# A change to a kernel

A Trainium2 kernel in Tile for eight cores. Each change is traced through the code before it is run; then its result is given, and at the end why.

## The reference

~~~python
import numpy as np
import jax
import jax.numpy as jnp
def _softmax(x, axis=-1):
    return jax.nn.softmax(x, axis=axis)
def _gelu(x):
    return jax.nn.gelu(x, approximate=True)
def _silu(x):
    return jax.nn.silu(x)
def _sigmoid(x):
    return jax.nn.sigmoid(x)
def _layernorm(x, axis=-1, eps=1e-05):
    m = jnp.mean(x, axis=axis, keepdims=True)
    v = jnp.var(x, axis=axis, keepdims=True)
    return (x - m) / jnp.sqrt(v + eps)
def _scatter_add(tgt, idx, src, axis=0):
    return tgt.at[idx].add(src)
def _segment_sum(src, seg, n):
    return jax.ops.segment_sum(src, seg, n)
kernel_name = 'mk_xattn_seq_d1_seqx_r2_d6ad87'
def setup_float32(seed: int=0):
    np.random.seed(seed)
    _w = jnp.asarray
    def _rec_inputs():
        import jax
        import jax.numpy as jnp
        _rk = jax.random.key(0)
        x = -0.000719 + 1.001 * jax.random.normal(jax.random.fold_in(_rk, 1), (4, 2048, 640), jnp.float32)
        _lenS = 2048 - jax.random.randint(jax.random.fold_in(_rk, 7), (4,), 0, max(1, 2048 // 4) + 1, jnp.int32)
        _lenS2 = 77 - jax.random.randint(jax.random.fold_in(_rk, 8), (4,), 0, max(1, 77 // 4) + 1, jnp.int32)
        _ctx_2048P = jax.random.normal(jax.random.fold_in(_rk, 11), (4, 16, 1024), jnp.float32)
        _ctx_2048c = jax.random.dirichlet(jax.random.fold_in(_rk, 511), 0.3 * jnp.ones((16,), jnp.float32), (4, 77))
        _ctx_2048t = jnp.einsum('bsk,bkd->bsd', _ctx_2048c, _ctx_2048P)
        _ctx_2048t = _ctx_2048t * jax.lax.rsqrt(jnp.mean(jnp.square(_ctx_2048t)) + 1e-12) * 0.953939
        ctx_2048 = 0.00257118 + 0.99863 * (_ctx_2048t + 0.3 * jax.random.normal(jax.random.fold_in(_rk, 611), (4, 77, 1024), jnp.float32))
        fside_S_0 = jax.random.uniform(jax.random.fold_in(_rk, 12), (2048,), jnp.float32, 0.0, 0.999706)
        return (x, ctx_2048, fside_S_0)
    x, ctx_2048, fside_S_0 = _rec_inputs()
    def _L0_xattn_setup():
        import jax, jax.numpy as jnp
        import numpy as np
        HEADS = 20
        NUM_TOKENS = 4
        IP_SCALE = 1.0
        SEM_SCALE = 0.5
        RESCALE = 1.0
        EPS = 1e-12
        def _l2norm(x, axis=-1):
            n = jnp.sqrt(jnp.sum(x * x, axis=axis, keepdims=True))
            return x / jnp.maximum(n, EPS)
        key = jax.random.key(0)
        ks = jax.random.split(key, 10)
        B, S, C = (2, 512, 640)
        T, E = (81, 1024)
        inp = {'hidden_states': jax.random.normal(ks[0], (B, S, C), jnp.float32), 'encoder_hidden_states': jax.random.normal(ks[1], (B, T, E), jnp.float32), 'spatial_mask': jax.random.uniform(ks[2], (S,), jnp.float32), 'W_q': jax.random.normal(ks[3], (C, C), jnp.float32) * C ** (-0.5), 'W_k': jax.random.normal(ks[4], (E, C), jnp.float32) * E ** (-0.5), 'W_v': jax.random.normal(ks[5], (E, C), jnp.float32) * E ** (-0.5), 'W_k_ip': jax.random.normal(ks[6], (E, C), jnp.float32) * E ** (-0.5), 'W_v_ip': jax.random.normal(ks[7], (E, C), jnp.float32) * E ** (-0.5), 'W_out': jax.random.normal(ks[8], (C, C), jnp.float32) * C ** (-0.5), 'b_out': jnp.zeros((C,), jnp.float32)}
        return inp
    _L0_xattn_all = _L0_xattn_setup()
    _L0_xattn_in = {k: v for k, v in _L0_xattn_all.items() if k in ('W_q', 'W_k', 'W_v', 'W_k_ip', 'W_v_ip', 'W_out', 'b_out')}
    del _L0_xattn_all
    return {'x': x, 'ctx_2048': ctx_2048, 'fside_S_0': fside_S_0, 'L0_xattn_W_q': _L0_xattn_in['W_q'], 'L0_xattn_W_k': _L0_xattn_in['W_k'], 'L0_xattn_W_v': _L0_xattn_in['W_v'], 'L0_xattn_W_k_ip': _L0_xattn_in['W_k_ip'], 'L0_xattn_W_v_ip': _L0_xattn_in['W_v_ip'], 'L0_xattn_W_out': _L0_xattn_in['W_out'], 'L0_xattn_b_out': _L0_xattn_in['b_out']}
def reference_float32(x, ctx_2048, fside_S_0, L0_xattn_W_q, L0_xattn_W_k, L0_xattn_W_v, L0_xattn_W_k_ip, L0_xattn_W_v_ip, L0_xattn_W_out, L0_xattn_b_out):
    import jax
    import jax.numpy as jnp
    def _L0_xattn_ref(hidden_states, encoder_hidden_states, spatial_mask, W_q, W_k, W_v, W_k_ip, W_v_ip, W_out, b_out):
        import jax, jax.numpy as jnp
        import numpy as np
        HEADS = 20
        NUM_TOKENS = 4
        IP_SCALE = 1.0
        SEM_SCALE = 0.5
        RESCALE = 1.0
        EPS = 1e-12
        def _l2norm(x, axis=-1):
            n = jnp.sqrt(jnp.sum(x * x, axis=axis, keepdims=True))
            return x / jnp.maximum(n, EPS)
        B, S, C = hidden_states.shape
        H = HEADS
        Dh = C // H
        attn_scale = Dh ** (-0.5)
        residual = hidden_states
        text_ehs = encoder_hidden_states[:, :-NUM_TOKENS]
        ip_ehs = encoder_hidden_states[:, -NUM_TOKENS:]
        def heads(x):
            return x.reshape(B, -1, H, Dh).transpose(0, 2, 1, 3)
        q = heads(hidden_states @ W_q)
        k_t = heads(text_ehs @ W_k)
        v_t = heads(text_ehs @ W_v)
        scores_t = jnp.einsum('bhsd,bhtd->bhst', q, k_t) * attn_scale
        probs_t = jax.nn.softmax(scores_t, axis=-1)
        text_out = jnp.einsum('bhst,bhtd->bhsd', probs_t, v_t)
        text_out = text_out.transpose(0, 2, 1, 3).reshape(B, S, C)
        k_ip = heads(ip_ehs @ W_k_ip)
        v_ip = heads(ip_ehs @ W_v_ip)
        attn_scores = jnp.einsum('bhsd,bhnd->bhsn', q, k_ip) * attn_scale
        qsem = jnp.einsum('bhst,bte->bhse', probs_t, text_ehs)
        qsem = _l2norm(qsem)
        ip_n = _l2norm(ip_ehs)
        sem = jnp.einsum('bhse,bne->bhsn', qsem, ip_n)
        sem = jax.lax.stop_gradient(sem)
        fused = attn_scores + SEM_SCALE * sem
        probs_ip = jax.nn.softmax(fused, axis=-1)
        probs_ip = probs_ip * spatial_mask[None, None, :, None]
        ip_out = jnp.einsum('bhsn,bhnd->bhsd', probs_ip, v_ip)
        ip_out = ip_out.transpose(0, 2, 1, 3).reshape(B, S, C)
        out = text_out + IP_SCALE * ip_out
        out = out @ W_out + b_out
        out = out + residual
        return out / RESCALE
    x = _L0_xattn_ref(x, ctx_2048, fside_S_0, L0_xattn_W_q, L0_xattn_W_k, L0_xattn_W_v, L0_xattn_W_k_ip, L0_xattn_W_v_ip, L0_xattn_W_out, L0_xattn_b_out)
    return x
_drawn_inputs = setup_float32
def setup_float32(seed=0):
    import zlib
    import numpy as np
    out = dict(_drawn_inputs(seed))
    spreads = {'L0_xattn_b_out': (0.0, 0.1)}
    factors = {}
    for name, (base, spread) in spreads.items():
        noise = np.random.default_rng([zlib.crc32(name.encode()), seed]).standard_normal(out[name].shape)
        drawn = base * np.exp(spread * noise) if base else spread * noise
        out[name] = jnp.asarray(drawn.astype(out[name].dtype))
    for name, factor in factors.items():
        out[name] = (out[name] * factor).astype(out[name].dtype)
    return out
def setup_inputs():
    return {k: jnp.asarray(v).astype(jnp.bfloat16) for k, v in setup_float32(0).items()}
def reference(**inputs):
    out = reference_float32(**{k: v.astype(jnp.float32) for k, v in inputs.items()})
    return jax.tree.map(lambda v: v.astype(jnp.bfloat16), out)
~~~

## The kernel

This version passes the check below.

~~~python
from contextlib import ExitStack
import numpy as np
import concourse.bass as bass
from concourse import mybir
from concourse.kernels.custom_comms import collective as chip_collective
from concourse.libnrt import PhysicalAddress, get_dma_mask_from_physical, logical_to_physical_core_id
BF = mybir.dt.bfloat16
F32 = mybir.dt.float32
ALU = mybir.AluOpType
ACTF = mybir.ActivationFunctionType
AX = mybir.AxisListType
H, D, C, E, T, NIP = 20, 32, 640, 1024, 73, 4
CT = T + NIP
G = 5
EPS2 = 1e-24
LNS = 2.0 ** 18
SCALE = 32 ** -0.5
ROWS = 1024
GX = T + 5
KV = GX + NIP
CHUNKS = [(0, 256), (256, 256), (512, 256), (768, 256)]
NMAX = 256
NEB = 3
Z_LO, Z_HI, Q_HI = 0.5, 2.0 ** 15, 2.0 ** 45
def input_shard_spec():
    ab = ("core_a", "core_b")
    return {
        "x": (ab, "hbm", None),
        "ctx_2048": (ab, None, None),
        "fside_S_0": ("hbm",),
    }
def kernel(tc, ins, outs):
    nc = tc.nc
    out = outs[0]
    x = ins["x"].rearrange("a s c -> (a s) c")
    ctx = ins["ctx_2048"].rearrange("a t e -> (a t) e")
    mask = ins["fside_S_0"]
    wq_d, wk_d, wv_d = ins["L0_xattn_W_q"], ins["L0_xattn_W_k"], ins["L0_xattn_W_v"]
    wki_d, wvi_d = ins["L0_xattn_W_k_ip"], ins["L0_xattn_W_v_ip"]
    wo_d, bo_d = ins["L0_xattn_W_out"], ins["L0_xattn_b_out"]
    NT = ROWS // 128
    of = out.rearrange("b s c -> (b s) c").rearrange("(r t p) c -> p r t c", r=8, p=128)
    with (
        tc.sbuf_pool(name="const", bufs=1) as cp,
        tc.sbuf_pool(name="work", bufs=2) as wp,
        tc.psum_pool(name="ps", bufs=2) as pp,
    ):
        early = ExitStack()
        ep = early.enter_context(tc.sbuf_pool(name="early", bufs=1, side="right"))
        nc.scalar.preload_act_table_set("natural_log_exp_and_others")
        xn = cp.tile([128, NT, C], BF, name="xn")
        xv = x.rearrange("(t p) c -> p t c", p=128)
        ctxn = cp.tile([CT, E], BF, name="ctxn")
        wq = cp.tile([128, 5, C], BF, name="wq")
        wk = ep.tile([128, 8, C], BF, name="wk")
        wki = ep.tile([128, 8, C], BF, name="wki")
        wv = ep.tile([128, 8, C], BF, name="wv")
        wvi = ep.tile([128, 8, C], BF, name="wvi")
        wo = cp.tile([128, 5, C], BF, name="wo")
        bb = cp.tile([128, C], BF, name="bb")
        mk = cp.tile([NT, 128], BF, name="mk")
        def wview(w):
            return w.rearrange("(k p) c -> p k c", p=128)
        T0 = CHUNKS[0][1] // 128
        XT = [(c0 // 128, (c0 + n) // 128) for c0, n in CHUNKS]
        def load_x(i):
            nc.sync.dma_start(out=xn[:, XT[i][0] : XT[i][1]], in_=xv[:, XT[i][0] : XT[i][1]])
        load_x(0)
        nc.sync.dma_start(out=ctxn[:], in_=ctx)
        nc.sync.dma_start(out=wq[:], in_=wview(wq_d))
        nc.sync.dma_start(out=wk[:, 0:4], in_=wview(wk_d)[:, 0:4])
        nc.sync.dma_start(out=wk[:, 4:8], in_=wview(wk_d)[:, 4:8])
        load_x(1)
        nc.sync.dma_start(out=mk[:], in_=mask[:].rearrange("(t p) -> t p", p=128))
        nc.sync.dma_start(out=wki[:], in_=wview(wki_d))
        load_x(2)
        nc.sync.dma_start(out=wv[:], in_=wview(wv_d))
        nc.sync.dma_start(out=wvi[:], in_=wview(wvi_d))
        for i in range(3, len(CHUNKS)):
            load_x(i)
        nc.sync.dma_start(out=wo[:], in_=wview(wo_d))
        nc.sync.dma_start(out=bb[:], in_=bo_d[:].unsqueeze(0).broadcast_to([128, C]))
        wu = cp.tile([128, 512], BF, name="wu")
        nc.vector.memset(wu[:], 0.0)
        def select(t, pattern, base, fill, op, mult=1):
            nc.gpsimd.affine_select(out=t, in_=t, pattern=pattern, compare_op=op, fill=fill, base=base, channel_multiplier=mult)
        ident = cp.tile([128, 128], BF, name="ident")
        nc.gpsimd.memset(ident[:], 0.0)
        select(ident[:], [[-1, 128]], 0, 1.0, ALU.not_equal)
        ones = cp.tile([128, T], BF, name="ones")
        nc.gpsimd.memset(ones[:], 1.0)
        pick = cp.tile([GX, 6], BF, name="pick")
        nc.gpsimd.memset(pick[:], 0.0)
        select(pick[:], [[-1, 6]], -72, 1.0, ALU.not_equal)
        nc.gpsimd.memset(pick[:, 0:1], 1.0)
        select(pick[:, 0:1], [[0, 1]], 72, 0.0, ALU.is_ge, mult=-1)
        eb = [cp.tile([128, H, NMAX], BF, name=f"eb{i}") for i in range(NEB)]
        two_ones = float(np.frombuffer(np.uint32(0x3F803F80).tobytes(), np.float32)[0])
        def ones_rows(e_):
            for g in range(G):
                nc.gpsimd.memset(e_[64:128, 4 * g : 4 * g + 4].bitcast(F32), two_ones)
        ones_rows(eb[0])
        hm = cp.tile([80, H, D], BF, name="hm")
        nc.gpsimd.memset(hm[:], 1.0)
        select(hm[:], [[-4, H], [0, D]], 0, 0.0, ALU.is_ge)
        select(hm[:], [[4, H], [0, D]], 3, 0.0, ALU.is_ge, mult=-1)
        for e_ in eb[1:]:
            ones_rows(e_)
        selrb = cp.tile([128, H, D], BF, name="selrb")
        nc.gpsimd.memset(selrb[:], 0.0)
        select(selrb[:], [[-1, H], [0, D]], -80, 1.0, ALU.not_equal)
        selrz = cp.tile([128, H, D], BF, name="selrz")
        nc.gpsimd.memset(selrz[:], 0.0)
        select(selrz[:], [[-1, H], [0, D]], 0, 1.0, ALU.not_equal)
        mkf = cp.tile([128, NT], F32, name="mkf")
        pas = [cp.tile([128, NMAX // 128, 128], BF, name=f"pa{i}") for i in range(2)]
        rzbs = [cp.tile([128, NMAX // 128, 128], BF, name=f"rzb{i}") for i in range(2)]
        for p_ in pas + rzbs:
            nc.gpsimd.memset(p_[:], 0.0)
        selm = cp.tile([128, G, T], BF, name="selm")
        nc.gpsimd.memset(selm[:], 0.0)
        for j in range(4):
            select(selm[:], [[-1, G], [0, T]], -32 * j, 1.0, ALU.not_equal)
        negm = cp.tile([128, 2, 4, 32], BF, name="negm")
        nc.gpsimd.memset(negm[:], 0.0)
        nhalf = cp.tile([128, 2 * H], F32, name="nhalf")
        nc.gpsimd.memset(nhalf[:], -0.5)
        zst = cp.tile([128, 3, len(CHUNKS)], F32, name="zst")
        safe = cp.tile([128, 4], F32, name="safe")
        safes = cp.tile([128, 8], F32, name="safes")
        onef = cp.tile([128, 1], F32, name="onef")
        nc.gpsimd.memset(onef[:], 1.0)
        bad = cp.tile([1, 1], mybir.dt.int32, name="bad")
        cT = cp.tile([128, 8, CT], BF, name="cT")
        cTv = ep.tile([128, 8, KV], BF, name="cTv")
        cTi = ep.tile([128, 8, KV], BF, name="cTi")
        nc.gpsimd.memset(cTv[:], 0.0)
        nc.gpsimd.memset(cTi[:], 0.0)
        repl = cp.tile([KV, H, NIP], BF, name="repl")
        nc.gpsimd.memset(repl[:], 0.0)
        select(repl[:], [[0, H], [-1, NIP]], -GX, 1.0, ALU.not_equal)
        cip2 = cp.tile([128, 8, NIP], BF, name="cip2")
        gx = cp.tile([128, GX], BF, name="gx")
        nc.vector.memset(gx[:], 0.0)
        nip = cp.tile([T, NIP], F32, name="nip")
        kT = cp.tile([128, G, T], BF, name="kT")
        kib = cp.tile([128, G, 4, NIP], BF, name="kib")
        vsb = cp.tile([128, C], BF, name="vsb")
        nc.vector.memset(vsb[:], 0.0)
        vall = cp.tile([KV, C], BF, name="vall")
        vib = cp.tile([128, H, D], BF, name="vib")
        nc.vector.memset(vib[:], 0.0)
        def mbank(dt=F32, n=512):
            return pp.tile([128, n], dt, name="mb", tag="m", bufs=3)
        def ctx_unit():
            pst = pp.tile([128, 8, 80], BF, name="pst", tag="m", bufs=3)
            for k in range(8):
                nc.tensor.transpose(pst[:, k, 0:CT], ctxn[:, 128 * k : 128 * k + 128], ident[0:CT, 0:CT])
            nc.vector.tensor_copy(out=cT[:], in_=pst[:, :, 0:CT])
            nc.vector.tensor_tensor(out=cip2[:], in0=cT[:, :, T:CT], in1=cT[:, :, T:CT], op=ALU.mult)
        def gram_unit():
            psg = mbank()
            for k in range(8):
                nc.tensor.matmul(psg[0:T, 0:CT], cT[:, k, 0:T], cT[:, k, :], start=(k == 0), stop=(k == 7))
            psn = mbank()
            for k in range(8):
                nc.tensor.matmul(psn[0:T, 0:NIP], ones[:, 0:T], cip2[:, k, :], start=(k == 0), stop=(k == 7))
            nc.vector.tensor_scalar(out=nip[:], in0=psn[0:T, 0:NIP], scalar1=EPS2, scalar2=None, op0=ALU.max)
            nc.scalar.activation(out=nip[:], in_=nip[:], func=ACTF.Ln, scale=LNS)
            nc.scalar.activation(out=nip[:], in_=nip[:], func=ACTF.Exp, scale=-0.5)
            nc.vector.tensor_copy(out=gx[0:T, 0:T], in_=psg[0:T, 0:T])
            nc.vector.scalar_tensor_tensor(out=gx[0:T, T:CT], in0=psg[0:T, T:CT], scalar=0.5 * LNS, in1=nip[:], op0=ALU.mult, op1=ALU.mult)
            nc.vector.memset(gx[0:T, CT:GX], 1.0)
        def k_unit():
            ps = mbank()
            for k in range(8):
                for g in range(G):
                    nc.tensor.matmul(ps[:, T * g : T * g + T], wk[:, k, 128 * g : 128 * g + 128], cT[:, k, 0:T], start=(k == 0 and g == 0), stop=(k == 7), skip_group_check=True)
            nc.vector.tensor_scalar(out=kT[:].rearrange("p g t -> p (g t)"), in0=ps[:, 0 : G * T], scalar1=SCALE, scalar2=None, op0=ALU.mult)
        def mask_unit():
            ps = mbank(BF)
            nc.tensor.transpose(ps[:, 0:NT], mk[:], ident[0:NT, 0:NT])
            nc.vector.tensor_copy(out=mkf[:], in_=ps[:, 0:NT])
        def ki_unit():
            nc.gpsimd.tensor_copy(out=cTv[:, :, 0:T], in_=cT[:, :, 0:T])
            nc.gpsimd.tensor_copy(out=cTi[:, :, GX:KV], in_=cT[:, :, T:CT])
            nc.vector.memset(kib[:], 0.0)
            ps = mbank()
            for g in range(G):
                for k in range(8):
                    nc.tensor.matmul(ps[:, 4 * g : 4 * g + 4], wki[:, k, 128 * g : 128 * g + 128], cT[:, k, T:CT], start=(k == 0), stop=(k == 7))
            psv = ps[:, 0 : 4 * G].rearrange("p (g n) -> p g n", n=NIP)
            for j in range(4):
                nc.vector.tensor_scalar(out=kib[32 * j : 32 * j + 32, :, j, :], in0=psv[32 * j : 32 * j + 32], scalar1=SCALE, scalar2=None, op0=ALU.mult)
        def v_unit(hf):
            cs = slice(320 * hf, 320 * hf + 320)
            ps2 = mbank()
            for k in range(8):
                nc.tensor.matmul(ps2[0:KV, 0:320], cTv[:, k], wv[:, k, cs], start=(k == 0), stop=False)
            for k in range(8):
                nc.tensor.matmul(ps2[0:KV, 0:320], cTi[:, k], wvi[:, k, cs], start=False, stop=(k == 7))
            nc.scalar.copy(out=vsb[0:T, cs], in_=ps2[0:T, 0:320])
            nc.vector.tensor_copy(out=vall[:, cs], in_=ps2[0:KV, 0:320])
        def vi_unit(hf):
            cs = slice(320 * hf, 320 * hf + 320)
            ps2 = mbank()
            nc.tensor.matmul(ps2[0:80, 0:320], repl[:].rearrange("p h n -> p (h n)"), vall[:, cs], start=True, stop=True)
            nc.vector.tensor_tensor(
                out=vib[0:80, 10 * hf : 10 * hf + 10],
                in0=ps2[0:80, 0:320].rearrange("p (h d) -> p h d", d=D),
                in1=hm[:, 10 * hf : 10 * hf + 10],
                op=ALU.mult,
            )
        def flag_unit():
            nc.vector.tensor_reduce(out=safe[:, 0:1], in_=zst[:, 0], axis=AX.X, op=ALU.min)
            nc.vector.tensor_reduce(out=safe[:, 1:2], in_=zst[:, 1], axis=AX.X, op=ALU.max)
            nc.vector.tensor_reduce(out=safe[:, 2:3], in_=zst[:, 2], axis=AX.X, op=ALU.max)
            nc.vector.tensor_scalar(out=safe[:, 0:1], in0=safe[:, 0:1], scalar1=Z_LO, scalar2=None, op0=ALU.is_ge)
            nc.vector.scalar_tensor_tensor(out=safe[:, 0:1], in0=safe[:, 1:2], scalar=Z_HI, in1=safe[:, 0:1], op0=ALU.is_le, op1=ALU.mult)
            nc.vector.scalar_tensor_tensor(out=safe[:, 3:4], in0=safe[:, 2:3], scalar=Q_HI, in1=safe[:, 0:1], op0=ALU.is_le, op1=ALU.mult)
        def flag_send():
            cc = late_s["cc"]
            cc.remote_dma_broadcast_einops(safes[:], safe[:, 3:4], remote_sem=cc.sems[NT], repeat="R p f -> S p (R f)")
        def flag_recv():
            cc = late_s["cc"]
            cc.wait_inc(cc.sems[NT], 16, acquire=[safes[:]])
            ps = mbank()
            nc.tensor.matmul(ps[0:1, 0:8], onef[:], safes[:], start=True, stop=True)
            tot = wp.tile([1, 1], F32, name="tot", bufs=1)
            nc.vector.tensor_reduce(out=tot[:], in_=ps[0:1, 0:8], axis=AX.X, op=ALU.add)
            nc.vector.tensor_scalar(out=bad[:], in0=tot[:], scalar1=1024.0, scalar2=None, op0=ALU.not_equal)
        NCH = len(CHUNKS)
        S = [dict() for _ in range(NCH)]
        def x_unit(ci, c):
            t0, n = CHUNKS[ci]
            if c == 0:
                S[ci]["xT"] = wp.tile([128, 5, NMAX], BF, name="xT", bufs=1)
                S[ci]["qT"] = wp.tile([128, 5, NMAX], BF, name="qT")
            xT = S[ci]["xT"]
            ps = mbank(BF)
            for t in range(n // 128):
                nc.tensor.transpose(ps[:, 128 * t : 128 * t + 128], xn[:, t0 // 128 + t, 128 * c : 128 * c + 128], ident[:])
            if ci == 0 and c % 2:
                nc.vector.tensor_copy(out=xT[:, c, 0:n], in_=ps[:, 0:n])
            else:
                nc.scalar.copy(out=xT[:, c, 0:n], in_=ps[:, 0:n])
        def q_unit(ci, g):
            t0, n = CHUNKS[ci]
            ps = mbank()
            for k in range(5):
                nc.tensor.matmul(ps[:, 0:n], wq[:, k, 128 * g : 128 * g + 128], S[ci]["xT"][:, k, 0:n], start=(k == 0), stop=(k == 4))
            nc.scalar.copy(out=S[ci]["qT"][:, g, 0:n], in_=ps[:, 0:n])
        def e_score(ci, g):
            t0, n = CHUNKS[ci]
            tiles = [pp.tile([128, 512], F32, name="pss", tag="sg", bufs=4) for _ in range(4)]
            for j in range(4):
                r = slice(32 * j, 32 * j + 32)
                nc.tensor.matmul(tiles[j][0:T, 0:n], kT[r, g], S[ci]["qT"][r, g, 0:n], start=True, stop=True)
            for j in range(4):
                nc.scalar.activation(out=eb[ci % NEB][0:T, 4 * g + j, 0:n], in_=tiles[j][0:T, 0:n], func=ACTF.Exp)
        def e_gram(ci, g):
            t0, n = CHUNKS[ci]
            e = eb[ci % NEB]
            w = wp.tile([GX, 4, NMAX], BF, name="w", bufs=2)
            S[ci]["w", g] = w
            for j in range(4):
                h = 4 * g + j
                pg = pp.tile([128, 512], F32, name="pge", tag="sg", bufs=4)
                nc.tensor.matmul(pg[0:GX, 0:n], gx[:], e[:, h, 0:n], start=True, stop=True)
                nc.vector.tensor_tensor(out=w[:, j, 0:n], in0=pg[0:GX, 0:n], in1=e[0:GX, h, 0:n], op=ALU.mult)
        def e_pick(ci, g):
            t0, n = CHUNKS[ci]
            tt = n // 128
            if g == 0:
                S[ci]["pw"] = pp.tile([128, 512], F32, name="pw", tag="wo", bufs=1)
            pwv = S[ci]["pw"][:, 0 : tt * 120].rearrange("p (t h s) -> p t h s", t=tt, h=H)
            w = S[ci].pop(("w", g))
            for j in range(4):
                for t in range(tt):
                    nc.tensor.matmul(pwv[:, t, 4 * g + j], w[:, j, 128 * t : 128 * t + 128], pick[:], start=True, stop=True)
        def ip_pool_units(ci):
            t0, n = CHUNKS[ci]
            tt = n // 128
            tt0 = t0 // 128
            th = tt * H
            d = {}
            bc = [128, th, NIP]
            def sm(name, *shape):
                return wp.tile([128, 4 * H, *shape], F32, name=name)[:, 0:th]
            def th2(a):
                return a.rearrange("p (t h) -> p t h", h=H)
            fast = ci == NCH - 1
            gp = nc.vector if fast else nc.gpsimd
            def c1():
                d["ws"] = ws = wp.tile([128, 4 * H, 6], F32, name="ws")
                nc.scalar.copy(out=ws[:, 0:th], in_=S[ci]["pw"][:, 0 : th * 6].rearrange("p (m s) -> p m s", s=6))
                d["q"], d["ec"], d["z"] = ws[:, 0:th, 0], ws[:, 0:th, 1:5], ws[:, 0:th, 5]
                d["z2"] = sm("z2")
                if fast:
                    gp.scalar_tensor_tensor(out=d["z2"], in0=d["z"], scalar=EPS2, in1=d["z"], op0=ALU.mult, op1=ALU.mult)
                else:
                    nc.scalar.activation(out=d["z2"], in_=d["z"], func=ACTF.Square, scale=EPS2 ** 0.5)
                nc.vector.tensor_tensor(out=d["z2"], in0=d["z2"], in1=d["q"], op=ALU.max)
                psi = mbank()
                for t in range(tt):
                    for g in range(G):
                        nc.tensor.matmul(
                            psi[:, 80 * t + 16 * g : 80 * t + 16 * g + 16],
                            S[ci]["qT"][:, g, 128 * t : 128 * t + 128],
                            kib[:, g].rearrange("p j n -> p (j n)"),
                            start=True, stop=True,
                        )
                d["fi"] = sm("fi", NIP)
                nc.scalar.copy(out=d["fi"], in_=psi[:, 0 : th * NIP].rearrange("p (m n) -> p m n", n=NIP))
            def c2():
                nc.scalar.activation(out=d["z2"], in_=d["z2"], func=ACTF.Ln, scale=LNS)
                nc.scalar.activation(out=d["z2"], in_=d["z2"], func=ACTF.Exp, scale=-0.5)
                d["fv"] = fv = sm("fu", NIP)
                gp.tensor_tensor(out=fv, in0=d["ec"], in1=d["z2"].unsqueeze(2).to_broadcast(bc), op=ALU.mult)
                gp.tensor_tensor(out=fv, in0=d["fi"], in1=fv, op=ALU.add)
                d["lz"] = sm("lz")
                nc.scalar.activation(out=d["lz"], in_=d["z"], func=ACTF.Ln)
                rz = rzbs[ci % 2]
                d["rz"] = rz
                nc.scalar.activation(out=rz[:, 0:tt, 0:H], in_=th2(d["lz"]), func=ACTF.Exp, scale=-1.0)
            def c3():
                pz = mbank(BF)
                for t in range(tt):
                    nc.tensor.transpose(pz[:, 128 * t : 128 * t + 128], d["rz"][:, t], ident[:])
                rzs = wp.tile([128, NMAX], BF, name="rzs")
                nc.scalar.copy(out=rzs[:, 0:n], in_=pz[:, 0:n])
                S[ci]["rzs"] = rzs
                S[ci]["rb"] = wp.tile([128, G, NMAX], BF, name="rball")
            def c4():
                fv = d["fv"]
                d["m2"], d["rs"] = sm("m2", 2), sm("rs")
                nc.vector.tensor_reduce(out=d["rs"], in_=fv, axis=AX.X, op=ALU.max)
                gp.tensor_tensor(out=fv, in0=fv, in1=d["rs"].unsqueeze(2).to_broadcast(bc), op=ALU.subtract)
            def c5():
                fv, rs, m2 = d["fv"], d["rs"], d["m2"]
                nc.scalar.activation(out=fv, in_=fv, func=ACTF.Exp)
                if fast:
                    gp.tensor_reduce(out=rs, in_=fv, axis=AX.X, op=ALU.add)
                else:
                    gp.tensor_tensor(out=m2, in0=fv[:, :, 0:2], in1=fv[:, :, 2:4], op=ALU.add)
                    gp.tensor_tensor(out=rs, in0=m2[:, :, 0], in1=m2[:, :, 1], op=ALU.add)
            def c6():
                rs = d["rs"]
                nc.scalar.activation(out=rs, in_=rs, func=ACTF.Ln)
                gp.tensor_tensor(out=rs, in0=d["lz"], in1=rs, op=ALU.subtract)
            def c7():
                fv, rs = d["fv"], d["rs"]
                nc.scalar.activation(out=rs, in_=rs, func=ACTF.Exp)
                gp.tensor_tensor(
                    out=th2(rs), in0=th2(rs),
                    in1=mkf[:, tt0 : tt0 + tt].unsqueeze(2).to_broadcast([128, tt, H]), op=ALU.mult)
                d["pa"] = pa = pas[ci % 2]
                gp.tensor_tensor(
                    out=pa[:, 0:tt, 0:80].rearrange("p t (h n) -> p t h n", n=NIP),
                    in0=fv.rearrange("p (t h) n -> p t h n", h=H),
                    in1=th2(rs).unsqueeze(3).to_broadcast([128, tt, H, NIP]),
                    op=ALU.mult)
            def c8():
                pt_ = mbank(BF)
                for t in range(tt):
                    nc.tensor.transpose(pt_[:, 128 * t : 128 * t + 128], d["pa"][:, t], ident[:])
                pt = wp.tile([128, NMAX], BF, name="pt")
                nc.scalar.copy(out=pt[:, 0:n], in_=pt_[:, 0:n])
                S[ci]["pt"] = pt
            def cz():
                ws = d["ws"]
                nc.vector.tensor_reduce(out=zst[:, 0, ci : ci + 1], in_=ws[:, 0:th, 5], axis=AX.X, op=ALU.min)
                nc.vector.tensor_reduce(out=zst[:, 1, ci : ci + 1], in_=ws[:, 0:th, 5], axis=AX.X, op=ALU.max)
                nc.vector.tensor_reduce(out=zst[:, 2, ci : ci + 1], in_=ws[:, 0:th, 0], axis=AX.X, op=ALU.max)
            return [c1, c2, c3, c4, c5, c6, c7, c8, cz]
        def r_unit(ci, g):
            t0, n = CHUNKS[ci]
            pr = mbank()
            nc.tensor.matmul(pr[:, 0:n], selrz[:, 4 * g : 4 * g + 4].rearrange("p h d -> p (h d)"), S[ci]["rzs"][:, 0:n], start=True, stop=True)
            nc.scalar.copy(out=S[ci]["rb"][:, g, 0:n], in_=pr[:, 0:n])
        def a_mid_unit(ci, g):
            t0, n = CHUNKS[ci]
            if g == 0:
                S[ci]["aT"] = wp.tile([128, G, NMAX], BF, name="aT")
            pv = mbank()
            nc.tensor.matmul(pv[:, 0:n], vib[:, 4 * g : 4 * g + 4].rearrange("p h d -> p (h d)"), S[ci]["pt"][:, 0:n], start=True, stop=False, skip_group_check=True)
            for j in range(4):
                h = 4 * g + j
                nc.tensor.matmul(pv[32 * j : 32 * j + 32, 0:n], vsb[:, 32 * h : 32 * h + 32], eb[ci % NEB][:, h, 0:n], start=False, stop=(j == 3), skip_group_check=True)
            nc.vector.tensor_tensor(out=S[ci]["aT"][:, g, 0:n], in0=pv[:, 0:n], in1=S[ci]["rb"][:, g, 0:n], op=ALU.mult)
        obs = {}
        def o_unit(ci, t, hf):
            t0, n = CHUNKS[ci]
            ti = t0 // 128 + t
            if hf == 0:
                ob = wp.tile([128, C], BF, name="ob", bufs=4)
                xb = wp.tile([128, C], F32, name="xb", bufs=2)
                nc.gpsimd.tensor_tensor(out=xb[:], in0=xn[:, ti], in1=bb[:], op=ALU.add)
                obs[ti] = ob, xb
            ob, xb = obs[ti]
            ps = mbank()
            cs = slice(320 * hf, 320 * hf + 320)
            aT = S[ci]["aT"]
            for k in range(5):
                nc.tensor.matmul(ps[:, 0:320], aT[:, k, 128 * t : 128 * t + 128], wo[:, k, cs], start=(k == 0), stop=(k == 4))
            nc.vector.tensor_tensor(out=ob[:, cs], in0=ps[:, 0:320], in1=xb[:, cs], op=ALU.add)
            if hf == 1:
                send(ti, ob)
        late_s = {}
        def send(ti, ob):
            everys, cc = late_s["everys"], late_s["cc"]
            ev = everys[ti]
            for arm in tc.SwitchCoreId([mybir.EngineType.Pool, mybir.EngineType.SP], n=256):
                me = arm.logical % 8
                root = arm.logical - me
                dst = logical_to_physical_core_id(root, arm.node_id_4, trn_type="TRN2")
                if me == 0:
                    if ti == 0:
                        cc.wait_entry_barrier(synchronizes=[everys[0][:]])
                    inc = 0
                    for r in range(1, 8):
                        p2 = logical_to_physical_core_id(root + r, arm.node_id_4, trn_type="TRN2")
                        inc += bin(get_dma_mask_from_physical(p2, dst)).count("1")
                    nc.sync.dma_start(out=of[:, 0, ti, :], in_=ob[:])
                    cc.wait_inc(cc.sems[ti], inc, acquire=[ev[:]])
                    nc.sync.dma_start(out=of[:, 1:8, ti, :], in_=ev[:])
                else:
                    pa_ = PhysicalAddress.from_phys(dst, node_id=arm.node_id_4)
                    cc.remote_dma(
                        ev[:, me - 1, :], ob[:], remote_sem=cc.sems[ti], pid=pa_.pnc, routing_id=pa_.rid,
                        dma_engine_mask=get_dma_mask_from_physical(arm.pa.phys, dst),
                    )
        NS = 256
        def exact_chunk(c0, mine):
            t0, tt = c0, NS // 128
            th = tt * H
            e = eb[0]
            xT = wp.tile([128, 5, NMAX], BF, name="xT", bufs=1)
            qT = wp.tile([128, 5, NMAX], BF, name="qT")
            for c in range(5):
                ps = mbank(BF)
                for t in range(tt):
                    nc.tensor.transpose(ps[:, 128 * t : 128 * t + 128], xn[:, t0 // 128 + t, 128 * c : 128 * c + 128], ident[:])
                nc.scalar.copy(out=xT[:, c, 0:NS], in_=ps[:, 0:NS])
            for g in range(G):
                ps = mbank()
                for k in range(5):
                    nc.tensor.matmul(ps[:, 0:NS], wq[:, k, 128 * g : 128 * g + 128], xT[:, k, 0:NS], start=(k == 0), stop=(k == 4))
                nc.scalar.copy(out=qT[:, g, 0:NS], in_=ps[:, 0:NS])
            for t in range(tt):
                for j in range(4):
                    ps = mbank()
                    for g in range(G):
                        nc.tensor.matmul(
                            ps[:, T * g : T * g + T], qT[32 * j : 32 * j + 32, g, 128 * t : 128 * t + 128], kT[32 * j : 32 * j + 32, g],
                            start=True, stop=True)
                    nc.vector.tensor_reduce(
                        out=negm[:, t, j, 0:G], in_=ps[:, 0 : G * T].rearrange("p (g t) -> p g t", t=T),
                        axis=AX.X, op=ALU.max, negate=True)
            ps = mbank(BF)
            for t in range(tt):
                nc.tensor.transpose(ps[:, 128 * t : 128 * t + 128], negm[:, t].rearrange("p j s -> p (j s)"), ident[:])
            mT = wp.tile([128, NS], BF, name="mT", bufs=1)
            nc.vector.tensor_copy(out=mT[:], in_=ps[:, 0:NS])
            pw = pp.tile([128, 512], F32, name="pw", tag="wo", bufs=1)
            pwv = pw[:, 0 : tt * 120].rearrange("p (t h s) -> p t h s", t=tt, h=H)
            for h in range(H):
                g, r = h // 4, slice(32 * (h % 4), 32 * (h % 4) + 32)
                ps = mbank()
                nc.tensor.matmul(ps[0:T, 0:NS], kT[r, g], qT[r, g, 0:NS], start=True, stop=False)
                nc.tensor.matmul(ps[0:T, 0:NS], selm[r, g], mT[r, 0:NS], start=False, stop=True)
                nc.scalar.activation(out=e[0:T, h, 0:NS], in_=ps[0:T, 0:NS], func=ACTF.Exp)
                pg = pp.tile([128, 512], F32, name="pge", tag="sg", bufs=4)
                nc.tensor.matmul(pg[0:GX, 0:NS], gx[:], e[:, h, 0:NS], start=True, stop=True)
                w = wp.tile([GX, 4, NMAX], BF, name="w", bufs=2)[:, 0]
                nc.vector.tensor_tensor(out=w[:, 0:NS], in0=pg[0:GX, 0:NS], in1=e[0:GX, h, 0:NS], op=ALU.mult)
                for t in range(tt):
                    nc.tensor.matmul(pwv[:, t, h], w[:, 128 * t : 128 * t + 128], pick[:], start=True, stop=True)
            ws = wp.tile([128, 4 * H, 6], F32, name="ws")
            nc.scalar.copy(out=ws[:, 0:th], in_=pw[:, 0 : th * 6].rearrange("p (m s) -> p m s", s=6))
            q_, ec, z = ws[:, 0:th, 0], ws[:, 0:th, 1:5], ws[:, 0:th, 5]
            psi = mbank()
            for t in range(tt):
                for g in range(G):
                    nc.tensor.matmul(
                        psi[:, 80 * t + 16 * g : 80 * t + 16 * g + 16], qT[:, g, 128 * t : 128 * t + 128],
                        kib[:, g].rearrange("p j n -> p (j n)"), start=True, stop=True)
            pa = pas[0]
            z2 = wp.tile([128, 4 * H], F32, name="z2")[:, 0:th]
            zm = wp.tile([128, 4 * H], F32, name="zm")[:, 0:th]
            rs = wp.tile([128, 4 * H], F32, name="rs")[:, 0:th]
            fv = wp.tile([128, 4 * H, NIP], F32, name="fu")[:, 0:th]
            bc = [128, th, NIP]
            nc.vector.tensor_tensor(out=z2, in0=z, in1=z, op=ALU.mult)
            nc.vector.scalar_tensor_tensor(out=z2, in0=z2, scalar=EPS2, in1=q_, op0=ALU.mult, op1=ALU.max)
            nc.gpsimd.tensor_tensor(out=z2, in0=z2, in1=nhalf[:, 0:th], op=ALU.pow)
            nc.vector.tensor_scalar(out=z2, in0=z2, scalar1=LNS ** -0.5, scalar2=None, op0=ALU.mult)
            nc.vector.tensor_tensor(
                out=zm.rearrange("p (t h) -> p t h", h=H), in0=z.rearrange("p (t h) -> p t h", h=H),
                in1=mkf[:, t0 // 128 : t0 // 128 + tt].unsqueeze(2).to_broadcast([128, tt, H]), op=ALU.mult)
            nc.vector.reciprocal(out=rs, in_=z)
            nc.vector.tensor_copy(out=pa[:, 0:tt, 80:100], in_=rs.rearrange("p (t h) -> p t h", h=H))
            nc.vector.tensor_tensor(out=fv, in0=ec, in1=z2.unsqueeze(2).to_broadcast(bc), op=ALU.mult)
            nc.vector.tensor_tensor(out=fv, in0=psi[:, 0 : th * NIP].rearrange("p (m n) -> p m n", n=NIP), in1=fv, op=ALU.add)
            nc.vector.tensor_reduce(out=rs, in_=fv, axis=AX.X, op=ALU.max)
            nc.vector.tensor_tensor(out=fv, in0=fv, in1=rs.unsqueeze(2).to_broadcast(bc), op=ALU.subtract)
            nc.scalar.activation(out=fv, in_=fv, func=ACTF.Exp)
            nc.vector.tensor_reduce(out=rs, in_=fv, axis=AX.X, op=ALU.add)
            nc.vector.reciprocal(out=rs, in_=rs)
            nc.vector.tensor_tensor(out=rs, in0=rs, in1=zm, op=ALU.mult)
            nc.vector.tensor_tensor(
                out=pa[:, 0:tt, 0:80].rearrange("p t (h n) -> p t h n", n=NIP), in0=fv.rearrange("p (t h) n -> p t h n", h=H),
                in1=rs.rearrange("p (t h) -> p t h", h=H).unsqueeze(3).to_broadcast([128, tt, H, NIP]), op=ALU.mult)
            pt_ = mbank(BF)
            for t in range(tt):
                nc.tensor.transpose(pt_[:, 128 * t : 128 * t + 128], pa[:, t], ident[:])
            pt = wp.tile([128, NMAX], BF, name="pt")
            nc.scalar.copy(out=pt[:, 0:NS], in_=pt_[:, 0:NS])
            aT = wp.tile([128, G, NMAX], BF, name="aT")
            for g in range(G):
                pr = mbank()
                nc.tensor.matmul(pr[:, 0:NS], selrb[:, 4 * g : 4 * g + 4].rearrange("p h d -> p (h d)"), pt[:, 0:NS], start=True, stop=True)
                pv = mbank()
                nc.tensor.matmul(pv[:, 0:NS], vib[:, 4 * g : 4 * g + 4].rearrange("p h d -> p (h d)"), pt[:, 0:NS], start=True, stop=False, skip_group_check=True)
                for j in range(4):
                    h = 4 * g + j
                    nc.tensor.matmul(pv[32 * j : 32 * j + 32, 0:NS], vsb[:, 32 * h : 32 * h + 32], e[:, h, 0:NS], start=False, stop=(j == 3), skip_group_check=True)
                rb = wp.tile([128, NMAX], BF, name="rb")
                nc.scalar.copy(out=rb[:, 0:NS], in_=pr[:, 0:NS])
                nc.vector.tensor_tensor(out=aT[:, g, 0:NS], in0=pv[:, 0:NS], in1=rb[:, 0:NS], op=ALU.mult)
            for t in range(tt):
                ti = t0 // 128 + t
                ob = wp.tile([128, C], BF, name="ob", bufs=4)
                xb = wp.tile([128, C], F32, name="xb", bufs=2)
                nc.vector.tensor_tensor(out=xb[:], in0=xn[:, ti], in1=bb[:], op=ALU.add)
                for hf in range(2):
                    ps = mbank()
                    cs = slice(320 * hf, 320 * hf + 320)
                    for k in range(5):
                        nc.tensor.matmul(ps[:, 0:320], aT[:, k, 128 * t : 128 * t + 128], wo[:, k, cs], start=(k == 0), stop=(k == 4))
                    nc.vector.tensor_tensor(out=ob[:, cs], in0=ps[:, 0:320], in1=xb[:, cs], op=ALU.add)
                nc.sync.dma_start(out=mine[128 * ti : 128 * ti + 128], in_=ob[:])
        mine_d = nc.dram_tensor("mine_d", [ROWS, C], BF)
        all_d = nc.dram_tensor("all_d", [8 * ROWS, C], BF)
        def exact():
            for c0 in range(0, ROWS, NS):
                exact_chunk(c0, mine_d)
            chip_collective(tc, "AllGather", ALU.bypass, [list(range(8))], [mine_d[:]], [all_d[:]])
            nc.sync.dma_start(out=out.rearrange("b s c -> (b s) c"), in_=all_d[:])
        def P(cost, f, *a):
            return cost, lambda: f(*a)
        CYC = 1 / 1950.0
        def x_fill(ci):
            return [P(CHUNKS[ci][1] * CYC, x_unit, ci, c) for c in range(5)]
        def q_fill(ci):
            return [P(5 * CHUNKS[ci][1] * CYC, q_unit, ci, g) for g in range(G)]
        def a_fill(ci):
            return [P(2 * CHUNKS[ci][1] * CYC + 0.25, a_mid_unit, ci, g) for g in range(G)]
        def r_fill(ci):
            return [P(CHUNKS[ci][1] * CYC, r_unit, ci, g) for g in range(G)]
        def o_fill(ci):
            return [P(5 * 320 * CYC, o_unit, ci, t, hf) for t in range(CHUNKS[ci][1] // 128) for hf in range(2)]
        def weave(chain, work, gap):
            res, work = [], list(work)
            for u in chain:
                res.append(P(0.1, u))
                acc = 0.0
                while work and acc < gap:
                    acc += work[0][0]
                    res.append(work.pop(0))
            return res + work
        ET = mybir.EngineType
        with ExitStack() as late, tc.manual_schedule(engines={ET.PE, ET.Activation, ET.DVE}):
            pwu = mbank()
            for _ in range(7):
                nc.tensor.matmul(pwu[:], wu[:, 0:128], wu[:], start=True, stop=True)
            for c in range(5):
                x_unit(0, c)
            ctx_unit()
            gram_unit()
            for g in range(G):
                q_unit(0, g)
            k_unit()
            def go_late():
                early.close()
                lp = late.enter_context(tc.sbuf_pool(name="late", bufs=1, side="right"))
                late_s["everys"] = everys = [lp.tile([128, 7, C], BF, name=f"every{t}") for t in range(NT)]
                late_s["cc"] = late.enter_context(
                    tc.collective(replica_groups=[list(range(8))], shared_outs=[ev[:] for ev in everys] + [safes[:]], sems=NT + 1))
            fills = []
            for ci in range(NCH):
                fl = x_fill(ci + 1) + q_fill(ci + 1) if ci + 1 < NCH else []
                if ci == 0:
                    fl += [P(0.1, mask_unit), P(1.3, ki_unit)]
                if ci == 1:
                    fl += [P(2.6, v_unit, 0), P(2.6, v_unit, 1), P(0.2, vi_unit, 0), P(0.2, vi_unit, 1), P(0, go_late)]
                if ci >= 2:
                    old = r_fill(ci - 2) + a_fill(ci - 2) + o_fill(ci - 2)
                    fl = [u for pair in zip(fl, old) for u in pair] + old[len(fl):] + fl[len(old):]
                fills.append(fl)
            CHAIN_AT = {1: 0, 2: 1, 3: 2, 4: 3, 5: 4, 6: 5, 7: 6, 9: 7, 8: 8}
            prev = None
            for ci in range(NCH):
                fl = fills[ci]
                ch = ip_pool_units(ci - 1) if ci else None
                total = sum(c for c, _ in fl)
                done = 0.0
                def run(pos):
                    nonlocal done
                    if ch and pos in CHAIN_AT:
                        ch[CHAIN_AT[pos]]()
                    while fl and done + fl[0][0] / 2 <= total * (pos + 1) / 10:
                        c, f = fl.pop(0)
                        f()
                        done += c
                for g in range(G):
                    e_score(ci, g)
                    if prev:
                        e_pick(*prev)
                    prev = ci, g
                    run(2 * g)
                    e_gram(ci, g)
                    run(2 * g + 1)
                for _, f in fl:
                    f()
            e_pick(*prev)
            last = NCH - 1
            held = r_fill(last - 1) + a_fill(last - 1) + o_fill(last - 1)
            for _, f in weave(ip_pool_units(last), held, 0.6):
                f()
            for g in range(G):
                r_unit(last, g)
            flag_unit()
            flag_send()
            for g in range(G):
                a_mid_unit(last, g)
            for t in range(CHUNKS[last][1] // 128):
                for hf in range(2):
                    o_unit(last, t, hf)
            flag_recv()
        rv = nc.values_load(bad[:], min_val=0, max_val=1)
        with tc.If(rv > 0):
            exact()
~~~

## The check

Each version is built for the chip and then run in the instruction-level simulator with its race detector on. The run must end, and the outputs must be finite and agree with the reference within bounds. A version can fail by a data race, a semaphore race, a deadlock, NaN or inf, wrong values, a read of memory that it has not written, or a refusal by the build. The simulator fills memory that was never written with NaN and refuses most reads of bytes that still belong to an earlier tile. Tile gives a tile its slot at its first write; tiles of one tag take their slots in the order in which the code first writes them, while other ready work may be reordered; a deadlock over slots is found when the kernel is built.

## Change 1, to the kernel above

~~~diff
--- before.py
+++ after.py
@@ -231,25 +231,40 @@
             nc.vector.tensor_scalar(out=bad[:], in0=tot[:], scalar1=1024.0, scalar2=None, op0=ALU.not_equal)
         NCH = len(CHUNKS)
         S = [dict() for _ in range(NCH)]
-        def x_unit(ci, c):
-            t0, n = CHUNKS[ci]
-            if c == 0:
+        def x_unit(ci, u):
+            t0, n = CHUNKS[ci]
+            if u == 0:
                 S[ci]["xT"] = wp.tile([128, 5, NMAX], BF, name="xT", bufs=1)
                 S[ci]["qT"] = wp.tile([128, 5, NMAX], BF, name="qT")
-            xT = S[ci]["xT"]
-            ps = mbank(BF)
-            for t in range(n // 128):
-                nc.tensor.transpose(ps[:, 128 * t : 128 * t + 128], xn[:, t0 // 128 + t, 128 * c : 128 * c + 128], ident[:])
-            if ci == 0 and c % 2:
-                nc.vector.tensor_copy(out=xT[:, c, 0:n], in_=ps[:, 0:n])
+            cs = (0, 1, 2) if u == 0 else (3, 4)
+            ps = mbank(BF, 1024)
+            for i, c in enumerate(cs):
+                for t in range(n // 128):
+                    nc.tensor.transpose(ps[:, n * i + 128 * t : n * i + 128 * t + 128], xn[:, t0 // 128 + t, 128 * c : 128 * c + 128], ident[:])
+            dst = S[ci]["xT"][:, cs[0] : cs[-1] + 1, 0:n]
+            src = ps[:, 0 : n * len(cs)].rearrange("p (c n) -> p c n", n=n)
+            if ci == 0 and u:
+                nc.vector.tensor_copy(out=dst, in_=src)
             else:
-                nc.scalar.copy(out=xT[:, c, 0:n], in_=ps[:, 0:n])
+                nc.scalar.copy(out=dst, in_=src)
+        def pair_bank(ci, key, g):
+            if g % 2 == 0:
+                S[ci][key] = mbank()
+            n = CHUNKS[ci][1]
+            return S[ci][key][:, n * (g % 2) : n * (g % 2) + n]
+        def pair_done(ci, key, g):
+            if g % 2 == 0 and g < G - 1:
+                return None
+            n = CHUNKS[ci][1]
+            g0 = g - g % 2
+            return slice(g0, g + 1), S[ci].pop(key)[:, 0 : n * (g - g0 + 1)].rearrange("p (g n) -> p g n", n=n)
         def q_unit(ci, g):
             t0, n = CHUNKS[ci]
-            ps = mbank()
+            ps = pair_bank(ci, "psq", g)
             for k in range(5):
-                nc.tensor.matmul(ps[:, 0:n], wq[:, k, 128 * g : 128 * g + 128], S[ci]["xT"][:, k, 0:n], start=(k == 0), stop=(k == 4))
-            nc.scalar.copy(out=S[ci]["qT"][:, g, 0:n], in_=ps[:, 0:n])
+                nc.tensor.matmul(ps, wq[:, k, 128 * g : 128 * g + 128], S[ci]["xT"][:, k, 0:n], start=(k == 0), stop=(k == 4))
+            if done := pair_done(ci, "psq", g):
+                nc.scalar.copy(out=S[ci]["qT"][:, done[0], 0:n], in_=done[1])
         def e_score(ci, g):
             t0, n = CHUNKS[ci]
             tiles = [pp.tile([128, 512], F32, name="pss", tag="sg", bufs=4) for _ in range(4)]
@@ -375,19 +390,27 @@
             return [c1, c2, c3, c4, c5, c6, c7, c8, cz]
         def r_unit(ci, g):
             t0, n = CHUNKS[ci]
-            pr = mbank()
-            nc.tensor.matmul(pr[:, 0:n], selrz[:, 4 * g : 4 * g + 4].rearrange("p h d -> p (h d)"), S[ci]["rzs"][:, 0:n], start=True, stop=True)
-            nc.scalar.copy(out=S[ci]["rb"][:, g, 0:n], in_=pr[:, 0:n])
-        def a_mid_unit(ci, g):
-            t0, n = CHUNKS[ci]
-            if g == 0:
+            pr = pair_bank(ci, "psr", g)
+            nc.tensor.matmul(pr, selrz[:, 4 * g : 4 * g + 4].rearrange("p h d -> p (h d)"), S[ci]["rzs"][:, 0:n], start=True, stop=True)
+            if done := pair_done(ci, "psr", g):
+                nc.scalar.copy(out=S[ci]["rb"][:, done[0], 0:n], in_=done[1])
+        def a_unit(ci, u):
+            t0, n = CHUNKS[ci]
+            if u == 0:
                 S[ci]["aT"] = wp.tile([128, G, NMAX], BF, name="aT")
+            gs = range(2 * u, min(2 * u + 2, G))
             pv = mbank()
-            nc.tensor.matmul(pv[:, 0:n], vib[:, 4 * g : 4 * g + 4].rearrange("p h d -> p (h d)"), S[ci]["pt"][:, 0:n], start=True, stop=False, skip_group_check=True)
-            for j in range(4):
-                h = 4 * g + j
-                nc.tensor.matmul(pv[32 * j : 32 * j + 32, 0:n], vsb[:, 32 * h : 32 * h + 32], eb[ci % NEB][:, h, 0:n], start=False, stop=(j == 3), skip_group_check=True)
-            nc.vector.tensor_tensor(out=S[ci]["aT"][:, g, 0:n], in0=pv[:, 0:n], in1=S[ci]["rb"][:, g, 0:n], op=ALU.mult)
+            e = eb[ci % NEB]
+            for i, g in enumerate(gs):
+                nc.tensor.matmul(pv[:, n * i : n * i + n], vib[:, 4 * g : 4 * g + 4].rearrange("p h d -> p (h d)"), S[ci]["pt"][:, 0:n], start=True, stop=False, skip_group_check=True)
+            for i, g in enumerate(gs):
+                for j in range(4):
+                    h = 4 * g + j
+                    nc.tensor.matmul(pv[32 * j : 32 * j + 32, n * i : n * i + n], vsb[:, 32 * h : 32 * h + 32], e[:, h, 0:n], start=False, stop=(j == 3), skip_group_check=True)
+            sl = slice(gs[0], gs[-1] + 1)
+            nc.vector.tensor_tensor(
+                out=S[ci]["aT"][:, sl, 0:n], in0=pv[:, 0 : n * len(gs)].rearrange("p (g n) -> p g n", n=n),
+                in1=S[ci]["rb"][:, sl, 0:n], op=ALU.mult)
         obs = {}
         def o_unit(ci, t, hf):
             t0, n = CHUNKS[ci]
@@ -551,13 +574,16 @@
             return cost, lambda: f(*a)
         CYC = 1 / 1950.0
         def x_fill(ci):
-            return [P(CHUNKS[ci][1] * CYC, x_unit, ci, c) for c in range(5)]
+            return [P(2.5 * CHUNKS[ci][1] * CYC + 0.2, x_unit, ci, u) for u in range(2)]
         def q_fill(ci):
             return [P(5 * CHUNKS[ci][1] * CYC, q_unit, ci, g) for g in range(G)]
+        def r_fill(ci):
+            def two(gs):
+                for g in gs:
+                    r_unit(ci, g)
+            return [P(0.4, two, gs) for gs in ((0, 1), (2, 3), (4,))]
         def a_fill(ci):
-            return [P(2 * CHUNKS[ci][1] * CYC + 0.25, a_mid_unit, ci, g) for g in range(G)]
-        def r_fill(ci):
-            return [P(CHUNKS[ci][1] * CYC, r_unit, ci, g) for g in range(G)]
+            return [P(3 * CHUNKS[ci][1] * CYC + 0.25, a_unit, ci, u) for u in range(3)]
         def o_fill(ci):
             return [P(5 * 320 * CYC, o_unit, ci, t, hf) for t in range(CHUNKS[ci][1] // 128) for hf in range(2)]
         def weave(chain, work, gap):
@@ -574,8 +600,8 @@
             pwu = mbank()
             for _ in range(7):
                 nc.tensor.matmul(pwu[:], wu[:, 0:128], wu[:], start=True, stop=True)
-            for c in range(5):
-                x_unit(0, c)
+            for u in range(2):
+                x_unit(0, u)
             ctx_unit()
             gram_unit()
             for g in range(G):
@@ -605,35 +631,46 @@
                 ch = ip_pool_units(ci - 1) if ci else None
                 total = sum(c for c, _ in fl)
                 done = 0.0
-                def run(pos):
+                def take(pos):
                     nonlocal done
-                    if ch and pos in CHAIN_AT:
-                        ch[CHAIN_AT[pos]]()
+                    res = []
                     while fl and done + fl[0][0] / 2 <= total * (pos + 1) / 10:
                         c, f = fl.pop(0)
+                        res.append(f)
+                        done += c
+                    return res
+                for g in range(G):
+                    fa, fb = take(2 * g), take(2 * g + 1)
+                    e_score(ci, g)
+                    for i, f in enumerate(fa[:1]):
                         f()
-                        done += c
-                for g in range(G):
-                    e_score(ci, g)
                     if prev:
                         e_pick(*prev)
                     prev = ci, g
-                    run(2 * g)
+                    if ch and 2 * g in CHAIN_AT:
+                        ch[CHAIN_AT[2 * g]]()
+                    for f in fa[1:]:
+                        f()
                     e_gram(ci, g)
-                    run(2 * g + 1)
+                    if ch and 2 * g + 1 in CHAIN_AT:
+                        ch[CHAIN_AT[2 * g + 1]]()
+                    for f in fb:
+                        f()
                 for _, f in fl:
                     f()
             e_pick(*prev)
             last = NCH - 1
             held = r_fill(last - 1) + a_fill(last - 1) + o_fill(last - 1)
-            for _, f in weave(ip_pool_units(last), held, 0.6):
+            ch = ip_pool_units(last)
+            ch[2:4] = [ch[3], ch[2]]
+            for _, f in weave(ch, held, 0.6):
                 f()
-            for g in range(G):
-                r_unit(last, g)
+            for _, f in r_fill(last):
+                f()
             flag_unit()
             flag_send()
-            for g in range(G):
-                a_mid_unit(last, g)
+            for u in range(3):
+                a_unit(last, u)
             for t in range(CHUNKS[last][1] // 128):
                 for hf in range(2):
                     o_unit(last, t, hf)
~~~

### Trace

1. The diff in order:
- `x_unit`: now two units of 3 and 2 column blocks, into one `mbank(BF, 1024)`, with one copy into `xT[:, cs, 0:n]`.
- `pair_bank` / `pair_done`: a tile of tag "m" is kept in `S[ci][key]` for two consecutive `g`.
- `q_unit`: two groups share a bank "psq", with one ScalarE copy per pair.
- `r_unit`: the same with "psr", copying into `rb`.
- `a_unit` replaces `a_mid_unit`: two `g` share one bank `pv`, all `vib` matmuls come before all `vsb` matmuls, and one multiply writes `aT`.
- Fill lists: x has 2 units, r has 3, a has 3, with new costs.
- Loop: `take` replaces `run`; the first fill goes before `e_pick`, and chain units keep their positions.
- Tail: `ch[2:4]` swaps c3 and c4; `r_fill(last)` and three `a_unit` calls follow.

2. `x_unit`. Is the wider tile legal? 1024 bf16 elements are 2048 B, one bank. For u=0, i=2, t=1 the slice is 512+128 = 640 to 768. For u=1 the columns end at 512. All transposes have even, aligned runs, and the Trainium skill (PSUM) says a 2-byte transpose overwrites and never accumulates, so bits cleared by its neighbours do not matter. The copy reads `ps[:, 0:768]` as [128,3,256], which is exactly what was written; u=1 reads 512 columns as [128,2,256]. Destination `xT[:, 0:3]` and `xT[:, 3:5]` together cover all five blocks. Closed.

3. `q_unit` bank sharing. Columns are 0:256 for even g and 256:512 for odd g, in fp32, so 512 × 4 = 2048 B. Group g=0 runs k=0..4 to the end, and only then does g=1 issue its `start=(k == 0)`. That start clears bits of columns 0:256, but no later matmul adds to those columns, and the data stays. At g=1 `pair_done` gives slice(0,2) and 512 columns. At g=4 the test `g < G - 1` is false, so it gives slice(4,5) and 256 columns. Every qT block is written. `r_unit` has single-matmul groups, so the same argument covers it.

4. Can holding "psq" across fills exhaust tag "m" with its 3 slots? For ci=2 the zipped list is x0 r0 x1 r1 q0 r2 q1 a0 q2 a1 q3 a2 q4 o0, then the other o units. Between q0 and q1 stands r2 with one tile (g=4 only); between q2 and q3 stands a1 with one tile. A chain unit may add one more there (c1, c3 or c8 each take one). The held tile plus two others fits 3 slots, and the others are released by a copy or, for a1, a multiply that does not depend on the held one. For r, both g of a pair run inside one `two` call. No cycle.

5. Can the new order make `qT` (2 slots) deadlock? qT(ci+1) needs the slot of qT(ci-1), whose last reader is c1 of ci-1, issued after `e_gram(ci, 0)`. The first write of qT(ci+1) is the copy at q1. For ci=1 the total is 1.056+3.28+5.2+0.4 ≈ 9.94. At position 0 the limit is 0.994: x0 enters at 0.264, x1 at 0.79, q0 would need 1.38 and stays out. At position 1 q0 enters, but those fills run after c1. For ci=2 the total is about 10.75, and position 0 takes x0 and r0 only. Thus c1 precedes the first qT write in both cases.

6. Other moved items. At g=0 the leading fill now precedes `e_pick(ci-1, 4)`; x0 and the old r/a/o of ci-2 do not read "pw" of ci-1, and c1 still follows that pick. The next "pw" is first written at g=1, after c1's copy. In the tail swap, c4 needs `d["fv"]` from c2 and c3 needs `d["rz"]` from c2; both exist. c3 still sets `rzs` and `rb` before `r_fill(last)`. These close.

7. `a_unit`, u=0, gs = 0, 1, n=256. The issue order on TensorE under `manual_schedule` is:
- M1: `vib` of g=0 into `pv[:, 0:256]`, `start=True`.
- M2: `vib` of g=1 into `pv[:, 256:512]`, `start=True`.
- M3 to M6: `vsb` of heads 0..3 into quadrants 0..3, columns 0:256, `start=False`.
- M7 to M10: heads 4..7, columns 256:512, `start=False`.

Do M3 to M6 still add onto M1? `mbank()` is [128, 512] fp32, so both halves lie in the same 2 KiB bank. M1 sets the written bits of columns 0:256 in all four quadrants. M2 also writes 128 partitions with `start=True`. The Trainium skill (PSUM) says such a first matmul clears the bits of the whole bank over every quadrant it writes, then sets only the columns it outputs. After M2 the bits for columns 0:256 are clear and those for 256:512 set. M1's data is still there.

8. Following the bits onward: M3 writes partitions 0:32, columns 0:256 with `start=False` where the bit is clear, so it overwrites. M4, M5 and M6 do so in quadrants 1, 2 and 3. The image-prompt term of g=0 is therefore gone, and `pv[:, 0:256]` holds only the unnormalised text sum. M7 to M10 find their bits set and add correctly, so g=1 is right.

u=1 repeats this: g=2 loses its term and g=3 keeps it. u=2 has gs = 4 alone and one start, so it is right. `skip_group_check=True` on both kinds of matmul names no protection here. The old unit had a single start per bank, and `k_unit` writes `start=(k == 0 and g == 0)` for its shared bank, consistent with the bank-wide clearing.

9. Is the lost part large enough? Groups 0 and 2 are 8 of 20 heads, in every chunk. The lost term is softmax over 4 tokens times `v_ip` times a mask drawn from 0 to about 1, so several tenths in those channels, passed through `W_out` into an output whose residual is about unit size. That is a dense error of order 0.1 to 0.2, far above bf16 rounding. Nothing unwritten is read: the values stay finite. The flag path looks only at z and q statistics from `ws`, which `a_unit` does not touch, so the exact branch would not replace the result.

10. Weighing: slot, order and shape changes close in steps 2 to 6. The `a_unit` reordering loses a partial sum on every schedule, since the second start always precedes the first group's `start=False` matmuls in TensorE program order. The forecast is a finished run with finite but wrong outputs. The remaining doubt is whether the check's bounds would tolerate that loss, which its size makes unlikely.

Verdict before the run: it gives wrong values (chance of passing: 4 in 100).

### Result

The version gave wrong values.

~~~text
AssertionError: relative error 2.178594e-01 > 2e-2
assert 0.21785939480404234 < 0.02
~~~

## Trying a fix

Steps 7 and 8 already found this fault: in `a_unit` the second `vib` matmul's `start=True` clears the written bits of the first group's columns, so groups 0 and 2 lose the image-prompt term. The message's relative error 0.2179 against 2e-2 is that loss. One start per bank is needed.

~~~diff
--- before.py
+++ after.py
@@ -403,5 +403,5 @@
             e = eb[ci % NEB]
             for i, g in enumerate(gs):
-                nc.tensor.matmul(pv[:, n * i : n * i + n], vib[:, 4 * g : 4 * g + 4].rearrange("p h d -> p (h d)"), S[ci]["pt"][:, 0:n], start=True, stop=False, skip_group_check=True)
+                nc.tensor.matmul(pv[:, n * i : n * i + n], vib[:, 4 * g : 4 * g + 4].rearrange("p h d -> p (h d)"), S[ci]["pt"][:, 0:n], start=(i == 0), stop=False, skip_group_check=True)
             for i, g in enumerate(gs):
                 for j in range(4):
~~~

With `start=(i == 0)` the first `vib` matmul clears the bank in all four quadrants. The second finds clear bits in columns 256:512 and overwrites, so every `vsb` matmul then adds onto its own term. `k_unit` already uses this pattern. No tile, slot or order changes. The remaining risk is a second fault that the wrong values hid, though the failed run did reach the comparison without a race or deadlock. Chance of passing: 94 in 100.

The patched version passed the check.

The run confirms the cure: with one clearing start per bank the outputs agree with the reference, and no second fault showed in the simulator. The patched version was not run on a chip. It adds no ordering and gives up nothing of the change, since both pairs of groups still share a bank and one multiply. No other printed place needs the same mend: the pairs in "psq" and "psr" finish a group before the next start.

## Why change 1 failed

The deciding rule is on the Trainium skill's PSUM page: on trn2 a first matmul clears the written bits, not the data, of the whole 2 KiB bank over every 32-partition quadrant it writes.

In the passing kernel `a_mid_unit` took its own `mbank()` for each g, so no second start came between a group's start and its additions. A chip would be harmed too: the page measured this loss on trn2, with no error raised.

The trace in hindsight. Steps 7 and 8 decided it, and both hold.

Recounted: the totals of step 5 are 9.94 and 10.75, its limits at position 0 are 0.994 and 1.075, and the zipped order in step 4 matches. Step 9's size, "order 0.1 to 0.2", was an estimate; the measured error came out slightly above it, which removes the doubt left in step 10.

The patched version differs from the failing one only in the `start` flag, so in the simulator its pass bears out steps 2 to 6 on slots, `qT` order, the shared "psq" and "psr" banks and the swapped tail. It settles nothing about those on a chip.

To carry over. When a change packs two accumulation groups into one PSUM bank and interleaves them, list the matmuls in issue order and check that no later `start=True` on the same quadrants falls between a group's first matmul and its last addition. Disjoint columns do not protect the first group.
